# A change to a kernel

A Trainium2 kernel in raw Bass. Each change is traced through the code before it is run; then its result is given, and at the end why.

## The inputs

From the reference program:

~~~python
kernel_name = 'mk_gps_d1_gnn_r8_58dd70'
~~~

The reference program's inputs, by name, type and shape:

~~~text
x: float32 [1250, 1024]
src: int32 [40000]
dst: int32 [40000]
edge_weight: float32 [40000]
L0_gnn_W: float32 [1024, 1024]
L0_gnn_b: float32 [1024]
L0_mix_W_qkv: float32 [1024, 3072]
L0_mix_b_qkv: float32 [3072]
L0_mix_W_proj: float32 [1024, 1024]
L0_mix_b_proj: float32 [1024]
L0_ffn_router_weight: float32 [8, 1024]
L0_ffn_ff_pre_act_weight: float32 [8, 512, 1024]
L0_ffn_gate_weight: float32 [8, 512, 1024]
L0_ffn_ff_post_act_weight: float32 [8, 1024, 512]
~~~

## The kernel

This version passes the check below. Parts that the changes do not touch are left out, as marked.

~~~python
from contextlib import ExitStack, contextmanager
import concourse.bass as bass
from concourse import mybir
F32 = mybir.dt.float32
FR = mybir.dt.float32r
BF16 = mybir.dt.bfloat16
I32 = mybir.dt.int32
ALU = mybir.AluOpType
ACT = mybir.ActivationFunctionType
X = mybir.AxisListType.X
T = 1250
TT = 125
NT = T // TT
D = 1024
HC = D // 128
SC = 512
NG = 8
HG = 2
PAIRS = 4
KVW = 129
AW = 130
QCUT = [0, 418, 834, 1250]
UNITS = 2 * NT + 3 * PAIRS
NE = 40000
EC = NE // TT
BC = 8
EB = BC * TT
NBLK = EC // BC
BPG = NBLK // HG
NB = NT * NT
CHUNK = 128
CG = 4
NCH = -(-((NE + NB * (CHUNK - 1)) // CHUNK) // 8) * 8
NGR = NCH // CG
GT0 = 3
GL = (NGR - 2) // (2 * NT - GT0) // 2
BW = 129
MAGIC = 1.5 * 2.0**23
NX = 8
DFF = 512
FC = DFF // 128
CAP = 391
CAPR = CAP + 1
CA = CAPR // 4
EPS = 1.1920929e-07
LNEPS = 1e-05
class Count:
    def __init__(self, engine, sem):
        self.engine, self.sem, self.n = engine, sem, 0
    def then(self, instruction):
        instruction.then_inc(self.sem, 1)
        self.n = self.n + 1
        self.engine.wait_ge(self.sem, self.n)
    @contextmanager
    def loop(self, it, times, per):
        start = self.n
        self.n = start + it * per
        self.used = 0
        before = self.n
        inner = Body(self, before, per)
        yield inner
        assert inner.k == per, f"the body raises its semaphore {inner.k} times"
        self.n = start + times * per
class Body:
    def __init__(self, count, base, per):
        self.count, self.base, self.k = count, base, 0
    def then(self, instruction):
        instruction.then_inc(self.count.sem, 1)
        self.k += 1
        self.count.engine.wait_ge(self.count.sem, self.base + self.k)
def build(nc, x, edges_n, edges_c, w_c, wmain, bqkv, bg, wr_t, wpre, wgate, wpost, out, debug=None):
    with ExitStack() as ctx:
        names = [0]
        def at(off, shape, dt, name):
            t = nc.alloc_sbuf_tensor_at(name, shape, dt, offset=BASE + off)
            size = 4 if dt != BF16 else 2
            for n in shape[1:]:
                size *= n
            assert BASE + off + size <= nc.sbuf_usable_end, (name, BASE + off + size - nc.sbuf_usable_end)
            return t
        def sem(name):
            return ctx.enter_context(nc.semaphore(name))
        def dram(name, shape, dt=F32):
            return nc.dram_tensor(name, shape, dt).ap()
        BASE = -(-nc.sbuf_base // 32) * 32
        A = 0
        SL = A + 81920
        RAW = SL + 32768
        WR = RAW + 16384
        RR = WR + NB * BW * 4 + 16
        RR = -(-RR // 32) * 32
        xt_hi = at(A, [128, HC, T], FR, "xt_hi")
        xt_lo = at(A + 40000, [128, HC, T], FR, "xt_lo")
        s0_hi = at(SL, [128, 8, SC], FR, "s0_hi")
        s0_lo = at(SL + 16384, [128, 8, SC], FR, "s0_lo")
        raw = at(RAW, [128, 8, SC], F32, "raw")
# ... lines 97 to 127 left out
        def take(nbytes):
            nonlocal o
            r = o
            o += -(-nbytes // 32) * 32
            return r
# ... lines 133 to 152 left out
        CST = o
# ... lines 154 to 156 left out
        RECO = o
        rec = at(take(EC * 16), [TT, EC, 4], F32, "rec")
        PKO = o
# ... lines 160 to 163 left out
        EBO = o
# ... lines 165 to 167 left out
        ohs = at(CST + 10752, [128, 2, CG, 128], F32, "ohs")
        assert NCH * 16 <= 6656 and CST + 14848 <= PKO
        mvt = at(EBO, [128, 2, CG, 128], F32, "mvt")
        y_hi = at(A, [TT, NT, D], FR, "y_hi")
# ... lines 172 to 183 left out
        MW = TT * NT * (NT + 1) // 2
# ... lines 185 to 206 left out
        P = ctx.enter_context(nc.psum_tensor("P", [128, 8, 512], F32))
# ... lines 208 to 261 left out
        ohd_ok = sem("ohd_ok")
        ohs_ok = sem("ohs_ok")
        mv_ok = sem("mv_ok")
        adj_sum = sem("adj_sum")
# ... lines 266 to 318 left out
        MOE = 8 * NG
# ... lines 320 to 333 left out
        def _(sp):
            def load_group(g, first=False):
                for p in range(4):
                    if not first:
                        sp.wait_ge(lo_ok, g * 8 + 2 * p - 6)
                    sp.dma_start(raw[:, 2 * p:2 * p + 2, :], wm_v[:, g, 2 * p:2 * p + 2, :]).then_inc(raw_in[p], 16)
            for c in range(2):
                sp.dma_start(xin[:, c, :], x_v[:, c, :]).then_inc(x_in[c], 16)
            load_group(0, first=True)
            with sp.Fori(1, NT // 2) as it:
                for c in range(2):
                    sp.wait_ge(tr_done, it * 2 + c - 1)
                    sp.dma_start(xin[:, c, :], x_v[:, it * 2 + c, :]).then_inc(x_in[c], 16)
            with sp.Fori(0, HG) as cg:
                for k in range(1, 4):
                    load_group(cg * 3 + k)
# ... lines 350 to 353 left out
            for g in range(2):
                with sp.Fori(0, NT // 2) as it:
                    for c in range(2):
                        sp.wait_ge(g_evac, it * 2 + (g * NT + c + 1))
# ... lines 358 to 367 left out
            for c in range(2):
                sp.dma_start(xt2[:, c, :], x_v[:, c, :]).then_inc(res_in[c], 16)
                sp.dma_start(at2[:, c, :], att_v[:, c, :]).then_inc(res_in[c], 16)
            with sp.Fori(0, NT // 2 - 1) as it:
                for c in range(2):
                    sp.wait_ge(x2_ok, it * 2 + c + 1)
# ... lines 374 to 389 left out
            def load_moe(e, k, src):
                for p in range(4):
                    sp.wait_ge(lo_ok, e * 24 + (MOE + 8 * k + 2 * p - 6))
                    sp.dma_start(raw[:, 2 * p:2 * p + 2, :], src[:, 2 * p:2 * p + 2, :]).then_inc(raw_in[p], 16)
# ... lines 394 to 398 left out
            load_moe(0, 2, wpost[:, 0, :, :])
            with sp.Fori(0, NX - 1) as e:
                load_moe(e + 1, 0, wpre[:, e + 1, :, :])
                sp.wait_ge(etr, e * 8 + 8)
# ... lines 403 to 424 left out
        def _(act):
# ... lines 426 to 429 left out
            act.dma_start(bkt_d.rearrange("(p c) -> p c", p=TT), bkt[:, :]).then_inc(bkt_st, 16)
            def split_hi(g, dst, first=False, src=None):
                for s in range(8):
                    act.wait_ge(raw_in[s // 2], g * 16 + 16)
                    if not first:
                        act.wait_ge(w_used, g * 8 + (s - 7))
                    act.copy(dst[:, s, :], raw[:, s, :]).then_inc(hi_ok, 1)
            split_hi(0, s0_hi, first=True)
            with act.Fori(0, NT // 2) as it:
                for c in range(2):
                    act.wait_ge(var_ok, it * 2 + (c + 1))
                    act.activation(rstd[:, 0:1], rstd[:, 1:2], ACT.Sqrt).then_inc(std_ok, 1)
                    act.wait_ge(tr_done, it * 2 + (c + 1))
                    act.copy(xt_hi[:, :, bass.ds(it * 250 + c * TT, TT)].rearrange("p (b h) t -> p b h t", b=2),
                             P[:, 2 * c:2 * c + 2, 0:500].rearrange("p b (h t) -> p b h t", h=4)).then_inc(hi_x, 1)
            act.wait_ge(gstep, 2)
            act.dma_start(hist_d.rearrange("(a b) -> a b", a=NT), hist10[:, :]).then_inc(hist_st, 16)
            act.wait_ge(hist_st, 16)
            act.dma_start(hist[:, :], hist_d.rearrange("(p o) -> p o", o=1)).then_inc(hist_in, 16)
            act.wait_ge(bkt_st, 16)
            act.wait_ge(gstep, 6)
            def load_rows(cg, b):
                act.wait_ge(br_free, cg * BPG + (b + 1))
                act.dma_start(br[:, b % 2, :],
                              bkt_d[bass.ds(cg * (BPG * EB) + b * EB, EB)].partition_broadcast(NB)).then_inc(br_in[b % 2], 16)
            with act.Fori(0, HG) as cg:
                act.wait_ge(bias_free, cg + 1)
                for k in range(2):
                    act.dma_start(bkv[:, k, :], bqkv[bass.ds(cg * SC + (k + 1) * D, SC)].partition_broadcast(TT)).then_inc(bias_in, 16)
                act.dma_start(bq[:, :], bqkv[bass.ds(cg * SC, SC)].rearrange("(j p) -> p j", p=128),
                              allow_slow_non_contiguous=True).then_inc(bias_in, 16)
                for i in range(NT):
                    act.wait_ge(kv_evac, cg * 20 + (i + 1))
                    if i >= 2:
                        act.wait_ge(phik_ok, cg * NT + (i - 1))
                    act.activation(e_b[0:TT, i % 2, :], t_b[0:TT, i % 2, :], ACT.Exp).then_inc(act_step, 1)
                    act.activation(t_b[0:TT, i % 2, :], t_b[0:TT, i % 2, :], ACT.Relu).then_inc(er, 1)
                    if i == NT - 2:
                        split_hi(cg * 3 + 1, s0_hi)
                load_rows(cg, 0)
                for i in range(NT):
                    if i >= 2:
                        load_rows(cg, i - 1)
                    if i == NT - 2:
                        split_hi(cg * 3 + 2, s0_hi)
                act.wait_ge(phik_ok, cg * NT + NT)
                act.wait_ge(bias_in, cg * 48 + 48)
                for q in range(3 * PAIRS):
                    j, n = q // 3, QCUT[q % 3 + 1] - QCUT[q % 3]
                    if q == 3 * PAIRS - 1:
                        split_hi(cg * 3 + 3, s0_hi)
                    act.wait_ge(proj, cg * UNITS + (2 * NT + q + 1))
                    if q >= 2:
                        act.wait_ge(phiq_ok, cg * 12 + (q - 1))
                    act.activation(e_b[:, q % 2, 0:n], P[:, q % 4, 0:n], ACT.Exp, bias=bq[:, j:j + 1]).then_inc(act_step, 1)
                    act.activation(t_b[:, q % 2, 0:n], P[:, q % 4, 0:n], ACT.Relu, bias=bq[:, j:j + 1]).then_inc(q_evac, 1)
                    if q + 9 < BPG:
                        load_rows(cg, q + 9)
            def weighted(p, n):
                for c in range(CG):
                    if c % 2 == 0:
                        act.wait_ge(ohd_ok, n * 2 + (1 + c // 2))
                        act.copy(mvt[:, p, c:c + 2, TT:TT + 2], rl[:, bass.ds(n * CG + c, 2), 2:4]).then_inc(act_step, 1)
                    act.activation(mvt[:, p, c, 0:TT], ohd[:, p, c, 0:TT], ACT.Copy,
                                   scale=rl[:, bass.ds(n * CG + c, 1), 2]).then_inc(mv_ok, 1)
            act.wait_ge(phiq_ok, 24)
            for n in range(2 * NT):
                act.wait_ge(proj, HG * UNITS + n + 1)
                if n >= 2:
                    act.wait_ge(y_st[n % 2], 16 * (n // 2))
                act.copy(t_b[0:TT, n % 2, :], P[0:TT, n % 4, :]).then_inc(g_evac, 1)
                if n == GT0 - 1:
                    for p in range(2):
                        weighted(p, p)
                if n >= GT0:
                    with act.Fori(0, GL) as it:
                        for p in range(2):
                            weighted(p, it * 2 + (2 * GL * (n - GT0) + 2 + p))
                if n == NT - 2:
                    split_hi(7, s0_hi)
            zv = ein_d.rearrange("(p r) (h n) -> p (r h) n", p=128 - 16, h=2)
            act.dma_start(zv, zero[0:112, None, :].broadcast_to([112, NX * CAPR // 112 * 2, SC])).then_inc(ein_zero, 16)
            act.wait_ge(nrm_ok, 1)
            act.activation(nrm[:, :, :], nrm[:, :, :], ACT.Sqrt).then_inc(nrm_sq, 1)
            act.wait_ge(nsc_ok, 1)
            act.wait_ge(w_used, 8 * NG)
            for j in range(NT):
                act.wait_ge(y_in[j % 4], 16 * (j // 4 + 1))
                act.activation(y_hi[:, j, :], yraw[:, j % 4, :], ACT.Copy, scale=nsc[:, 0, j:j + 1]).then_inc(yh_ok, 1)
            def adj_hi(i, h):
                act.copy(w_hi[:, 5 * h:5 * h + 5, :],
                         adj[:, bass.ds(i * (NT * BW) + h * (5 * BW), 5 * BW)].rearrange("p (j c) -> p j c", c=BW)[:, :, 0:TT]).then_inc(wh_ok, 1)
            for h in range(2):
                adj_hi(0, h)
            with act.Fori(0, NT) as i:
                act.wait_ge(var2, i + 1)
                act.activation(rstd[:, 0:1], rstd[:, 1:2], ACT.Sqrt).then_inc(std2, 1)
            with act.Fori(0, NT // 2) as it:
                for c in range(2):
                    act.wait_ge(tr2, it * 2 + (c + 1))
                    act.copy(h2t[:, c, :, :].rearrange("p (b h) t -> p b (h t)", b=2), P[:, 2 * c:2 * c + 2, 0:500]).then_inc(h2t_ok, 1)
            act.wait_ge(dmax_ok, 1)
            act.activation(small["pr"][:, :, :], small["pr"][:, :, :], ACT.Exp).then_inc(exp_ok, 1)
            with act.Fori(0, NT // 2) as it:
                for c in range(2):
                    act.wait_ge(vb_mm, it * 2 + (c + 1))
                    act.copy(vb[:, :, bass.ds(it * 250 + c * TT, TT)].rearrange("p (b e) t -> p b e t", b=2),
                             P[0:TT, 2 * c:2 * c + 2, 0:500].rearrange("p b (e t) -> p b e t", e=4)).then_inc(vb_ok, 1)
            def split_moe(e, k, dst):
                for s in range(8):
                    act.wait_ge(raw_in[s // 2], e * 48 + 16 * (NG + k + 1))
                    if k == 0:
                        act.wait_ge(w_used, e * 24 + (MOE - 24 + s + 1 + 0))
                    else:
                        act.wait_ge(w_used, e * 24 + (MOE - 24 + 8 * k + s + 1))
                    act.copy(dst[:, s, :], raw[:, s, :]).then_inc(hi_ok, 1)
            def ex_split_hi(e1):
                for h in range(HC):
                    act.wait_ge(etr, e1 * 8 + (h + 1))
                    act.copy(ex_hi[:, h, :], P[:, h % 2, 0:CAPR]).then_inc(exh, 1)
            act.wait_ge(lg_evac, NT)
            act.wait_ge(vb_mm, NT)
            split_moe(0, 0, s0_hi)
            act.wait_ge(ein_st, 16 * 2 * NT)
            act.wait_ge(cs_mm, NX)
            split_moe(0, 1, s1_hi)
            split_moe(0, 2, s2_hi)
            ex_split_hi(0)
            def swiglu(e):
                for m in range(FC):
                    act.wait_ge(pg_mm, e * FC + (m + 1))
                    if m >= 2:
                        act.wait_ge(gf_ok, e * FC + (m - 1))
                    act.activation(sg[:, m % 2, :], P[:, 4 + m % 2, 0:CAPR], ACT.Silu).then_inc(sg_ok, 1)
                    act.wait_ge(gf_ok, e * FC + (m + 1))
                    act.copy(g_hi[:, m, :], gf[:, m % 2, :]).then_inc(gh_ok, 1)
            def results(e):
                for u in range(0, 8, 2):
                    act.wait_ge(dn_mm, e * 8 + (u + 1))
                    act.wait_ge(eo_st[u % 4], e * 32 + 16 * (u // 4))
                    act.copy(eo[:, u % 4, :], P[0:CA, 6 + u % 2, :]).then_inc(eo_ok, 1)
            with act.Fori(0, NX - 1) as e:
                swiglu(e)
                split_moe(e + 1, 0, s0_hi)
                split_moe(e + 1, 1, s1_hi)
                ex_split_hi(e + 1)
# ... lines 576 to 579 left out
        def _(pool):
# ... lines 581 to 607 left out
            for c in range(2):
                pool.wait_ge(scat[c], 16)
            with pool.Fori(0, NBLK // 2) as it:
                for c in range(2):
                    pool.wait_ge(rs_ok, it * 2 + (c + 1))
# ... lines 613 to 620 left out
            pool.dma_start(rl[:, :, :], rec_d.rearrange("(p k) f -> p k f", p=128)).then_inc(rl_in, 16)
            with pool.Fori(0, NT // 2) as it:
                for c in range(2):
                    pool.wait_ge(res_in[c], it * 32 + 32)
# ... lines 625 to 651 left out
        def _(dve):
            v = nc.vector
            steps = Count(dve, dve_step)
            def floor_div(dst, src, by, add=0.0):
                steps.then(v.tensor_scalar(dst, src, 1.0 / by, add / by - 0.498, ALU.mult, ALU.add))
                steps.then(v.tensor_scalar(dst, dst, MAGIC, MAGIC, ALU.add, ALU.subtract))
# ... lines 658 to 672 left out
            def split_lo(g, hi, lo):
                for s in range(8):
                    dve.wait_ge(hi_ok, g * 8 + (s + 1))
                    v.tensor_tensor(lo[:, s, :], raw[:, s, :], hi[:, s, :].bitcast(F32), ALU.subtract).then_inc(lo_ok, 1)
            def normalize(st, src, dst, var, std, n):
                for h in range(2):
                    ins = v.bn_stats(stats[:, h, :], src[:, h * SC:(h + 1) * SC])
                st.then(ins)
                v.memset(rstd[:, 0:1], 0.0)
                st.then(v.bn_aggr(mv[:, :], stats[:, :, :]))
                v.tensor_scalar(rstd[:, 1:2], mv[:, 1:2], LNEPS, None, ALU.add).then_inc(var, 1)
                dve.wait_ge(std, n)
                st.then(v.reciprocal(rstd[:, 0:1], rstd[:, 0:1]))
                return v.tensor_scalar(dst, src, mv[:, 0:1], rstd[:, 0:1], ALU.subtract, ALU.mult)
            with dve.Fori(0, NT // 2) as it, steps.loop(it, NT // 2, 6) as st:
                for c in range(2):
                    dve.wait_ge(x_in[c], it * 16 + 16)
# ... lines 690 to 692 left out
                    v.tensor_tensor(xt_lo[:, :, sl].rearrange("p (b h) t -> p b h t", b=2),
                                    P[:, 2 * c:2 * c + 2, 0:500].rearrange("p b (h t) -> p b h t", h=4),
                                    xt_hi[:, :, sl].bitcast(F32).rearrange("p (b h) t -> p b h t", b=2),
                                    ALU.subtract).then_inc(lo_x, 1)
            split_lo(0, s0_hi, s0_lo)
            dve.wait_ge(graph_mm, 1)
            steps.then(v.tensor_tensor(hq[:, :, :], P[0:80, 7, 0:80].rearrange("p (a b) -> p a b", a=8), mask80[:, :, :], ALU.mult))
# ... lines 700 to 718 left out
            def places(cg, b, st):
                dve.wait_ge(br_in[b % 2], cg * (8 * BPG) + 16 * (b // 2 + 1))
                v.tensor_scalar(oht[:, :], br[:, b % 2, :], iotap[0:NB, 0:1], None, ALU.is_equal).then_inc(br_free, 1)
                dve.wait_ge(br_free, cg * BPG + (b + 3))
                dve.wait_ge(graph_mm, cg * BPG + (GM0 + b))
                st.then(v.tensor_tensor_scan(sm[:, :], oht[:, :], oht[:, :], carry[:, 0:1], ALU.add, ALU.max))
                st.then(v.tensor_copy(carry[:, :], sm[:, EB - 1:EB]))
                v.scalar_tensor_tensor(out=sm[:, :], in0=sm[:, :], scalar=base1[:, 0:1], in1=oht[:, :],
                                       op0=ALU.add, op1=ALU.mult).then_inc(sm_ok, 1)
            def records(cg, b, st):
                c = b % 2
                dve.wait_ge(graph_mm, cg * BPG + (GM0 + b + 1))
                pos = P[0:TT, 7, 256:256 + BC]
                st.then(v.tensor_scalar(pk[:, 0, :], pos, 1.0 / CHUNK, -0.498, ALU.mult, ALU.add))
                st.then(v.tensor_scalar(pk[:, 0, :], pk[:, 0, :], MAGIC, MAGIC, ALU.add, ALU.subtract))
                st.then(v.scalar_tensor_tensor(out=pk[:, 1, :], in0=pk[:, 0, :], scalar=-float(CHUNK), in1=pos,
                                               op0=ALU.mult, op1=ALU.add))
                dve.wait_ge(scat[c], cg * (8 * BPG * BC) + (16 + 16 * BC * (b // 2)))
                st.then(v.scalar_tensor_tensor(out=idx[:, c, :], in0=pk[:, 1, :], scalar=float(NCH), in1=pk[:, 0, :],
                                               op0=ALU.mult, op1=ALU.add))
                v.tensor_copy(rs[:, c, :, :], rec[:, bass.ds(cg * (BPG * BC) + b * BC, BC), :]).then_inc(rs_ok, 1)
            def attention(cg, j, st):
                for gg in range(5):
# ... lines 742 to 746 left out
                    st.then(v.reciprocal(z, z))
                    if gg == 0 and j >= 2:
                        dve.wait_ge(sa_st[j % 2], cg * 32 + 16)
                    for t in range(2):
# ... lines 751 to 753 left out
                    ins.then_inc(at_evac, 1)
            with dve.Fori(0, HG) as cg, steps.loop(cg, HG, 2 * BPG + 4 * BPG + 2 * 20) as st:
                dve.wait_ge(bias_in, cg * 48 + 48)
                for i in range(NT):
# ... lines 758 to 765 left out
                    if i == NT - 2:
                        split_lo(cg * 3 + 1, s0_hi, s0_lo)
                for i in range(NT):
                    dve.wait_ge(proj, cg * UNITS + (NT + i + 1))
# ... lines 770 to 772 left out
                                    bkv[:, 1, :].rearrange("p (j c) -> p j c", j=PAIRS), ALU.add).then_inc(kv_evac, 1)
                    if i == 0:
                        dve.wait_ge(er, cg * NT + NT)
                        v.scalar_tensor_tensor(out=phik[:, NT - 1, :], in0=e_b[0:TT, (NT - 1) % 2, :], scalar=1.0,
                                               in1=t_b[0:TT, (NT - 1) % 2, :], op0=ALU.min, op1=ALU.add).then_inc(phik_ok, 1)
                    if i >= 2:
                        if i >= 3:
                            records(cg, i - 3, st)
                        places(cg, i - 2, st)
                    if i == NT - 2:
                        split_lo(cg * 3 + 2, s0_hi, s0_lo)
                dve.wait_ge(kv_mm, cg * NT + NT)
                for h in range(2):
                    for a in range(2):
                        r = slice(64 * a, 64 * a + 64)
                        src = P[r, 4 + h, 0:2 * KVW].rearrange("p (j c) -> p j c", j=2)
                        v.tensor_copy(kvblk[r, 2 * h:2 * h + 2, 64 * a:64 * a + 64], src[:, :, 64 * a:64 * a + 64]).then_inc(kvblk_ok, 1)
                        v.tensor_copy(kvblk[r, 2 * h:2 * h + 2, 128 + a:129 + a], src[:, :, 128:129]).then_inc(kvblk_ok, 1)
                for q in range(3 * PAIRS):
                    j, a = q // 3, QCUT[q % 3]
                    n = QCUT[q % 3 + 1] - a
                    if q == 3 * PAIRS - 1:
                        split_lo(cg * 3 + 3, s0_hi, s0_lo)
                    dve.wait_ge(q_evac, cg * 12 + (q + 1))
                    if q % 3 == 0 and j >= 2:
                        dve.wait_ge(at_mm, cg * 20 + 5 * (j - 1))
                    ins = v.scalar_tensor_tensor(out=phiq[:, j % 2, a:a + n], in0=e_b[:, q % 2, 0:n], scalar=1.0,
                                                 in1=t_b[:, q % 2, 0:n], op0=ALU.min, op1=ALU.add)
                    ins.then_inc(phiq_ok, 1)
                    records(cg, q + 7, st)
                    places(cg, q + 8, st)
                    if q % 3 == 0 and j >= 1:
                        attention(cg, j - 1, st)
                records(cg, BPG - 1, st)
                attention(cg, PAIRS - 1, st)
                for c in range(2):
                    dve.wait_ge(sa_st[c], cg * 32 + 32)
                v.memset(mv[:, :], 0.0).then_inc(bias_free, 1)
            step = NB * BW // 4
            for k in range(4):
                v.memset(adj[:, k * step:(k + 1) * step], 0.0)
            v.memset(rstd[:, 0:1], 0.0).then_inc(adj_sum, 2 * CG)
            dve.wait_ge(rl_in, 16)
            def one_hots(p, n, k):
                a, oh, done = ((1, ohd, ohd_ok), (0, ohs, ohs_ok))[k // 2]
                h = k % 2
                v.tensor_tensor(oh[:, p, 2 * h:2 * h + 2, 0:TT], iota[:, None, :].broadcast_to([128, 2, TT]),
                                rl[:, bass.ds(n * CG + 2 * h, 2), a:a + 1].broadcast_to([128, 2, TT]), ALU.is_equal).then_inc(done, 1)
            def offsets(n):
                return nc.values_load_multi_w_load_instructions(offs[0:1, bass.ds(n * CG, 2 * CG)], engines=[dve.engine],
                                                                min_val=0, max_val=(NB - 1) * BW)[1]
            def add_blocks(p, n, at_, more=True):
                dve.wait_ge(ch_mm, n + 1)
                for c in range(CG):
                    blk = adj[:, bass.ds(at_[CG * p + c], BW)]
                    dve.wait_ge(adj_sum, n * CG + (2 * CG + c))
                    v.tensor_tensor(blk, blk, P[0:TT, 4 + 2 * p + c // 2, (c % 2) * BW:(c % 2 + 1) * BW], ALU.add).then_inc(adj_sum, 1)
                    if more:
                        one_hots(p, n + 2, c)
            for p in range(2):
                for k in range(4):
                    one_hots(p, p, k)
            for k in range(2 * NT - GT0):
                if k + GT0 == NT - 1:
                    split_lo(7, s0_hi, s0_lo)
                with dve.Fori(0, GL) as it:
                    at_ = offsets(it * 2 + 2 * GL * k)
                    for p in range(2):
                        add_blocks(p, it * 2 + (2 * GL * k + p), at_)
            at_ = offsets(NGR - 2)
            for p in range(2):
                add_blocks(p, NGR - 2 + p, at_, more=False)
            dve.wait_ge(adj_sum, NCH + 2 * CG)
            a4 = adj[:, :].rearrange("p (d s c) -> p d s c", d=NT, s=NT)
            v.tensor_reduce(nrm[:, 0, :], a4[:, :, :, TT].rearrange("p d s -> p s d"), X, ALU.add)
            v.tensor_reduce(nrm[:, 1, :], a4[:, :, :, TT + 1].rearrange("p d s -> p s d"), X, ALU.add)
            v.tensor_reduce(nrm[:, 2, :], a4[:, :, :, TT + 2], X, ALU.add)
            steps.then(v.tensor_reduce(nrm[:, 3, :], a4[:, :, :, TT + 3], X, ALU.add))
            for k in range(4):
                ins = v.tensor_scalar(nrm[:, k, :], nrm[:, k, :], 1.0 if k % 2 else 1e-30, None, ALU.max)
            ins.then_inc(nrm_ok, 1)
            dve.wait_ge(nrm_sq, 1)
            for k in range(2):
                steps.then(v.tensor_tensor(nsc[:, k, :], nrm[:, 2 * k, :], nrm[:, 2 * k + 1, :], ALU.mult))
            v.reciprocal(nsc[:, :, :], nsc[:, :, :]).then_inc(nsc_ok, 1)
            dve.wait_ge(nsc_ok, 1)
            for j in range(NT):
                dve.wait_ge(yh_ok, j + 1)
                v.scalar_tensor_tensor(out=y_lo[:, j, :], in0=yraw[:, j % 4, :], scalar=nsc[:, 0, j:j + 1],
                                       in1=y_hi[:, j, :].bitcast(F32), op0=ALU.mult, op1=ALU.subtract).then_inc(yl_ok, 1)
            def adj_lo(i, h, k):
                dve.wait_ge(wh_ok, k)
                v.tensor_tensor(w_lo[:, 5 * h:5 * h + 5, :],
                                adj[:, bass.ds(i * (NT * BW) + h * (5 * BW), 5 * BW)].rearrange("p (j c) -> p j c", c=BW)[:, :, 0:TT],
                                w_hi[:, 5 * h:5 * h + 5, :].bitcast(F32), ALU.subtract).then_inc(wl_ok, 1)
            for h in range(2):
                adj_lo(0, h, h + 1)
            def adj_hi_dve(i, h, k):
                dve.wait_ge(wh_free, k)
                v.tensor_copy(w_hi[:, 5 * h:5 * h + 5, :],
                              adj[:, bass.ds(i * (NT * BW) + h * (5 * BW), 5 * BW)].rearrange("p (j c) -> p j c", c=BW)[:, :, 0:TT]).then_inc(wh_ok, 1)
            dve.wait_ge(bg_in, 16)
            def residual(i, c, n_res, st):
                dve.wait_ge(agg_mm, n_res)
                st.then(v.scalar_tensor_tensor(out=gt2[:, c, :], in0=P[0:TT, 2 * c:2 * c + 2, :].rearrange("p b n -> p (b n)"),
                                               scalar=nsc[:, 1, bass.ds(i, 1)], in1=bgb[:, :], op0=ALU.mult, op1=ALU.add))
                dve.wait_ge(res_ok, n_res)
                v.scalar_tensor_tensor(out=xt2[:, c, :], in0=gt2[:, c, :], scalar=0.0, in1=xt2[:, c, :],
                                       op0=ALU.max, op1=ALU.add).then_inc(x2_ok, 1)
                dve.wait_ge(x2_ok, n_res)
                normalize(st, xt2[:, c, :], at2[:, c, :], var2, std2, n_res).then_inc(h2_ok, 1)
            with dve.Fori(0, NT // 2 - 1) as it, steps.loop(it, NT // 2 - 1, 8) as st:
                for c in range(2):
                    for h in range(2):
                        adj_hi_dve(it * 2 + (c + 1), h, it * 4 + (2 * c + h + 1))
                        adj_lo(it * 2 + (c + 1), h, it * 4 + (2 * c + h + 3))
                    residual(it * 2 + c, c, it * 2 + (c + 1), st)
            for h in range(2):
                adj_hi_dve(NT - 1, h, 2 * (NT - 2) + h + 1)
                adj_lo(NT - 1, h, 2 * (NT - 1) + h + 1)
            for c in range(2):
                residual(NT - 2 + c, c, NT - 1 + c, steps)
            s = small
            with dve.Fori(0, NT // 2) as it:
                for c in range(2):
                    dve.wait_ge(lg_mm, it * 2 + (c + 1))
                    v.tensor_copy(s["lg"][:, bass.ds(it * 2 + c, 1), :], P[0:TT, 4 + c, None, 0:NX]).then_inc(lg_evac, 1)
            dve.wait_ge(lg_evac, NT)
            def per_token(a):
                return a[:, :, None].broadcast_to([TT, NT, NX])
            def per_expert(a):
                return a[:, None, :].broadcast_to([TT, NT, NX])
# ... lines 905 to 927 left out
            for w, oh in (("wk1", "ohe1"), ("wk2", "ohe2")):
                steps.then(v.tensor_tensor(s["cand"][:, :, :], s[oh][:, :, :], per_token(s[w]), ALU.mult))
                steps.then(v.tensor_tensor(s["v"][:, :, :], s["v"][:, :, :], s["cand"][:, :, :], ALU.add))
            with dve.Fori(0, NT // 2) as it:
                for c in range(2):
                    for h in range(2):
# ... lines 934 to 939 left out
            dve.wait_ge(vb_ok, NT)
            with dve.Fori(0, NX // 2) as it:
                for c in range(2):
                    e = it * 2 + c
# ... lines 944 to 983 left out
            def ex_split_lo(e1):
                for h in range(HC):
                    dve.wait_ge(exh, e1 * 8 + (h + 1))
                    v.tensor_tensor(ex_lo[:, h, :], P[:, h % 2, 0:CAPR], ex_hi[:, h, :].bitcast(F32), ALU.subtract).then_inc(exl, 1)
            def moe_lo(e, k, hi, lo):
                for q in range(8):
                    dve.wait_ge(hi_ok, e * 24 + (MOE + 8 * k + q + 1))
                    v.tensor_tensor(lo[:, q, :], raw[:, q, :], hi[:, q, :].bitcast(F32), ALU.subtract).then_inc(lo_ok, 1)
            def swiglu(e, st):
                for m in range(FC):
                    dve.wait_ge(sg_ok, e * FC + (m + 1))
                    v.tensor_tensor(gf[:, m % 2, :], sg[:, m % 2, :], P[:, 2 + m % 2, 0:CAPR], ALU.mult).then_inc(gf_ok, 1)
                    dve.wait_ge(gh_ok, e * FC + (m + 1))
                    v.tensor_tensor(g_lo[:, m, :], gf[:, m % 2, :], g_hi[:, m, :].bitcast(F32), ALU.subtract).then_inc(gl_ok, 1)
            def results(e):
                for u in range(8):
                    dve.wait_ge(dn_mm, e * 8 + (u + 1))
                    if u >= 4:
                        dve.wait_ge(eo_st[u % 4], e * 32 + 16)
                    v.tensor_copy(eo[:, u % 4, :], P[0:CA, 6 + u % 2, :]).then_inc(eo_ok, 1)
                for c in range(4):
                    dve.wait_ge(eo_st[c], e * 32 + 32)
            moe_lo(0, 0, s0_hi, s0_lo)
            dve.wait_ge(ein_st, 16 * 2 * NT)
            dve.wait_ge(cs_mm, NX)
            moe_lo(0, 1, s1_hi, s1_lo)
            moe_lo(0, 2, s2_hi, s2_lo)
            ex_split_lo(0)
            with dve.Fori(0, NX - 1) as e:
                swiglu(e, None)
                moe_lo(e + 1, 0, s0_hi, s0_lo)
                moe_lo(e + 1, 1, s1_hi, s1_lo)
                ex_split_lo(e + 1)
                results(e)
                moe_lo(e + 1, 2, s2_hi, s2_lo)
            swiglu(NX - 1, None)
            results(NX - 1)
            for i in range(NT):
                c = i % 2
                dve.wait_ge(g1_in[c], 32 * (i // 2 + 1))
                dve.wait_ge(x2_in[c], 16 * (i // 2 + 1))
                steps.then(v.scalar_tensor_tensor(out=x2t[:, c, :], in0=r1t[:, c, :], scalar=s["wk1"][:, i:i + 1], in1=x2t[:, c, :],
                                                  op0=ALU.mult, op1=ALU.add))
                v.scalar_tensor_tensor(out=x2t[:, c, :], in0=r2t[:, c, :], scalar=s["wk2"][:, i:i + 1], in1=x2t[:, c, :],
                                       op0=ALU.mult, op1=ALU.add).then_inc(o_ok, 1)
        @block.tensor
        def _(pe):
            mm = nc.tensor.matmul
            def three(out, lh, ll, rh, rl_, first, last):
                mm(out, lh, rh, start=first, stop=False)
                mm(out, lh, rl_, start=False, stop=False)
                return mm(out, ll, rh, start=False, stop=last)
            pe.wait_ge(const_ok, 9)
            with pe.Fori(0, NT // 2) as it:
                for c in range(2):
                    pe.wait_ge(xn_ok, it * 2 + (c + 1))
                    for h in range(HC):
                        ins = nc.tensor.transpose(P[:, 2 * c + h // 4, (h % 4) * TT:(h % 4 + 1) * TT],
                                                  xin[:, c, h * 128:(h + 1) * 128], ident[0:TT, 0:TT])
                    ins.then_inc(tr_done, 1)
                    pe.wait_ge(lo_x, it * 2 + (c + 1))
            pe.wait_ge(ohb_ok, 2)
            for k in range(EC // 8):
                ins = mm(P[0:80, 7, 0:80], oh_d[:, 8 * k:8 * k + 8, :].rearrange("p a b -> p (a b)"),
                         oh_s[:, 8 * k:8 * k + 8, :].rearrange("p a b -> p (a b)"), start=(k == 0), stop=(k == EC // 8 - 1))
            ins.then_inc(graph_mm, 1)
            pe.wait_ge(gstep, 1)
            mm(P[0:NT, 7, 128:128 + NT], sel80[:, :], hs[:, :], start=True, stop=True).then_inc(graph_mm, 1)
            pe.wait_ge(gstep, 3)
            mm(P[0:NB, 7, 160:161], upper[:, :], nch[:, 0:1], start=True, stop=True).then_inc(graph_mm, 1)
            pe.wait_ge(gstep, 4)
            mm(P[0:1, 6, 0:NCH], ones[0:NB, 0:1], ge[:, :], start=True, stop=True).then_inc(graph_mm, 1)
            pe.wait_ge(gstep, 6)
            def positions(cg, b):
                pe.wait_ge(sm_ok, cg * BPG + (b + 1))
                for c in range(BC):
                    ins = mm(P[0:TT, 7, 256 + c:257 + c], sm[:, c * TT:(c + 1) * TT], ones[0:NB, 0:1], start=True, stop=True)
                ins.then_inc(graph_mm, 1)
            def row_tile(out, i, g, first, last):
                for s in range(8):
                    if first:
                        pe.wait_ge(lo_ok, g * 8 + (s + 1))
                    ins = three(out, xt_hi[:, s, i * TT:(i + 1) * TT], xt_lo[:, s, i * TT:(i + 1) * TT],
                                s0_hi[:, s, :], s0_lo[:, s, :], s == 0, s == 7)
                    if last and s < 7:
                        ins.then_inc(w_used, 1)
                return ins
            def kv_tile(cg, i):
                pe.wait_ge(kv_evac, cg * 20 + (NT + i + 1))
                pe.wait_ge(phik_ok, cg * NT + (i + 1))
                if i == 0:
                    pe.wait_ge(at_evac, cg * 20 + 1)
                for j in range(PAIRS):
                    ins = mm(P[:, 4 + j // 2, (j % 2) * KVW:(j % 2 + 1) * KVW], phik[:, i, j * 128:(j + 1) * 128],
                             vt[:, i % 2, j, :], start=(i == 0 and j % 2 == 0), stop=(i == NT - 1), skip_group_check=True)
                ins.then_inc(kv_mm, 1)
            def attend(cg, j):
                pe.wait_ge(phiq_ok, cg * 12 + 3 * (j + 1))
                if j == 0:
                    pe.wait_ge(kvblk_ok, cg * 8 + 8)
                for gg in range(5):
                    u = 5 * j + gg
                    if u >= 2:
                        pe.wait_ge(at_evac, cg * 20 + u)
                    for t in range(2):
                        i = 2 * gg + t
                        ins = mm(P[0:TT, 4 + u % 2, t * AW:(t + 1) * AW], phiq[:, j % 2, i * TT:(i + 1) * TT],
                                 kvblk[:, j, :], start=True, stop=True)
                    ins.then_inc(at_mm, 1)
            with pe.Fori(0, HG) as cg:
                for i in range(NT):
                    if i >= 4:
                        pe.wait_ge(kv_evac, cg * 20 + (i - 3))
                    ins = row_tile(P[0:TT, i % 4, :], i, cg * 3, i == 0, i == NT - 1)
                    ins.then_inc(proj, 1)
                    if i == NT - 1:
                        pe.wait_ge(proj, cg * UNITS + (i + 1))
                        pe.nop().then_inc(w_used, 1)
                for i in range(NT):
                    pe.wait_ge(kv_evac, cg * 20 + (NT + i - 3))
                    ins = row_tile(P[0:TT, (NT + i) % 4, :], i, cg * 3 + 1, i == 0, i == NT - 1)
                    ins.then_inc(proj, 1)
                    if i == NT - 1:
                        pe.wait_ge(proj, cg * UNITS + (NT + i + 1))
                        pe.nop().then_inc(w_used, 1)
                    if i >= 1:
                        kv_tile(cg, i - 1)
                    if i >= 3:
                        positions(cg, i - 3)
                kv_tile(cg, NT - 1)
                for q in range(3 * PAIRS):
                    j, a = q // 3, QCUT[q % 3]
                    n = QCUT[q % 3 + 1] - a
                    if q < 4:
                        pe.wait_ge(kv_evac, cg * 20 + (2 * NT - 3 + q))
                    else:
                        pe.wait_ge(q_evac, cg * 12 + (q - 3))
                    for s in range(8):
                        if q == 0:
                            pe.wait_ge(lo_ok, cg * 24 + (16 + s + 1))
                        ins = three(P[:, q % 4, 0:n], s0_hi[:, s, j * 128:(j + 1) * 128], s0_lo[:, s, j * 128:(j + 1) * 128],
                                    xt_hi[:, s, a:a + n], xt_lo[:, s, a:a + n], s == 0, s == 7)
                        if q == 3 * PAIRS - 1 and s < 7:
                            ins.then_inc(w_used, 1)
                    ins.then_inc(proj, 1)
                    if q == 3 * PAIRS - 1:
                        pe.wait_ge(proj, cg * UNITS + UNITS)
                        pe.nop().then_inc(w_used, 1)
                    positions(cg, q + 7)
                    if q % 3 == 0 and j >= 1:
                        attend(cg, j - 1)
                positions(cg, BPG - 1)
                attend(cg, PAIRS - 1)
            def chunk_group(p, n):
                pe.wait_ge(ohs_ok, n * 2 + 2)
                pe.wait_ge(adj_sum, n * CG + CG)
                for c in range(CG):
                    pe.wait_ge(mv_ok, n * CG + (c + 1))
                    b, a = 4 + 2 * p + c // 2, (c % 2) * BW
                    mm(P[0:TT, b, a:a + TT + 2], ohs[:, p, c, 0:TT], mvt[:, p, c, 0:TT + 2], start=True, stop=True)
                    ins = mm(P[0:TT, b, a + TT + 2:a + BW], ohd[:, p, c, 0:TT], mvt[:, p, c, TT:TT + 2], start=True, stop=True)
                ins.then_inc(ch_mm, 1)
            for n in range(2 * NT):
                g, i = n // NT, n % NT
                if n >= 4:
                    pe.wait_ge(g_evac, n - 3)
                ins = row_tile(P[0:TT, n % 4, :], i, 6 + g, i == 0, i == NT - 1)
                ins.then_inc(proj, 1)
                if i == NT - 1:
                    pe.wait_ge(proj, HG * UNITS + n + 1)
                    pe.nop().then_inc(w_used, 1)
                if n >= GT0:
                    with pe.Fori(0, GL) as it:
                        for p in range(2):
                            chunk_group(p, it * 2 + (2 * GL * (n - GT0) + p))
            for p in range(2):
                chunk_group(p, NGR - 2 + p)
            def aggregate(c, it, h0):
                for j in range(NT):
                    pe.wait_ge(yl_ok, j + 1)
                    if j % 5 == 0:
                        pe.wait_ge(wl_ok, it * 4 + (2 * c + j // 5 + 1))
                    for h in range(2):
                        ins = three(P[0:TT, 2 * c + h, :], w_hi[:, j, :], w_lo[:, j, :], y_hi[:, j, h * SC:(h + 1) * SC],
                                    y_lo[:, j, h * SC:(h + 1) * SC], j == 0, j == NT - 1)
                    if j == 4:
                        ins.then_inc(wh_free, 1)
                ins.then_inc(agg_mm, 1)
            pe.wait_ge(g_evac, 2 * NT)
            with pe.Fori(0, NT // 2) as it:
                for c in range(2):
                    if c == 0:
                        pass
                    aggregate(c, it, 0)
                    pe.wait_ge(agg_mm, it * 2 + (c + 1))
                    pe.nop().then_inc(wh_free, 1)
                    pe.wait_ge(x2_ok, it * 2 + c) if False else None
            pe.wait_ge(x2_ok, NT)
            pe.wait_ge(h2_in, 16)
            pe.wait_ge(wr_in, 16)
            for i in range(NT):
                c = i % 2
                for h in range(HC):
                    ins = nc.tensor.transpose(P[:, 2 * c + h // 4, (h % 4) * TT:(h % 4 + 1) * TT],
                                              h2a[:, i, h * 128:(h + 1) * 128], ident[0:TT, 0:TT])
                ins.then_inc(tr2, 1)
                pe.wait_ge(h2t_ok, i + 1)
                for h in range(HC):
                    ins = mm(P[0:TT, 4 + c, 0:NX], h2t[:, c, h, :], wrt[:, h, :], start=(h == 0), stop=(h == HC - 1))
                ins.then_inc(lg_mm, 1)
                pe.wait_ge(lg_evac, i + 1)
            with pe.Fori(0, NT // 2) as it:
                for c in range(2):
                    pe.wait_ge(diag_ok, it * 2 + (c + 1))
                    for h in range(2):
                        ins = mm(P[0:TT, 2 * c + h, 0:500], ones[0:TT, 0:TT], diag[:, c, 4 * h:4 * h + 4, :].rearrange("p a b -> p (a b)"),
                                 start=True, stop=True)
                    ins.then_inc(vb_mm, 1)
                    pe.wait_ge(vb_ok, it * 2 + (c + 1))
            with pe.Fori(0, NX // 2) as it:
                for c in range(2):
                    at_ = 0
                    for i in range(NT):
                        pe.wait_ge(cmp_ok, it * 20 + (c * NT + i + 1))
                        for j in range(i + 1):
                            ins = mm(P[0:TT, 6, bass.ds(it * 2 + (c + j * NX), 1)], cmpm[:, c, at_ + j * TT:at_ + (j + 1) * TT],
                                     onesb[0:TT, 0:1], start=(i == 0), stop=(i == NT - 1), skip_group_check=True)
                        at_ += (i + 1) * TT
                    ins.then_inc(cs_mm, 1)
            def transposes(e1):
                pe.wait_ge(rows_in, e1 * 16 + 16)
                for h in range(HC):
                    if h >= 2:
                        pe.wait_ge(exl, e1 * 8 + (h - 1))
                    for a in range(4):
                        ins = nc.tensor.transpose(P[:, h % 2, a * CA:(a + 1) * CA], rows[:, a, h * 128:(h + 1) * 128], ident[0:CA, 0:CA])
                    ins.then_inc(etr, 1)
            def up(e):
                for m in range(FC):
                    ms = slice(m * 128, (m + 1) * 128)
                    if m >= 2:
                        pe.wait_ge(gf_ok, e * FC + (m - 1))
                    for k, (hi, lo) in enumerate(((s0_hi, s0_lo), (s1_hi, s1_lo))):
                        for h in range(HC):
                            if m == 0:
# ... lines 1229 to 1231 left out
                            ins = three(P[:, 2 + 2 * k + m % 2, 0:CAPR], hi[:, h, ms], lo[:, h, ms], ex_hi[:, h, :], ex_lo[:, h, :],
                                        h == 0, h == HC - 1)
                            if m == FC - 1 and not (k == 1 and h == HC - 1):
                                ins.then_inc(w_used, 1)
                    ins.then_inc(pg_mm, 1)
# ... lines 1237 to 1253 left out
            transposes(0)
            with pe.Fori(0, NX - 1) as e:
                up(e)
                transposes(e + 1)
# ... lines 1258 to 1260 left out
def kernel(x, src, dst, edge_weight, L0_gnn_W, L0_gnn_b, L0_mix_W_qkv, L0_mix_b_qkv, L0_mix_W_proj, L0_mix_b_proj,
# ... lines 1262 to 1287 left out
    args = [nc.dram_tensor(k, a.shape, mybir.dt.from_np(a.dtype), kind="ExternalInput").ap() for k, a in arrays.items()]
    out = nc.dram_tensor("out", [T, D], F32, kind="ExternalOutput").ap()
# ... lines 1290 to 1293 left out
~~~

## The check

Each version is built for the chip and then run in the instruction-level simulator with its race detector on. The run must end, and the outputs must be finite and agree with the reference within bounds. A version can fail by a data race, a semaphore race, a deadlock, NaN or inf, wrong values, a read of memory that it has not written, or a refusal by the build. The simulator fills memory that was never written with NaN and refuses most reads of bytes that still belong to an earlier tile.

## Change 1, to the kernel above

~~~diff
--- before.py
+++ after.py
@@ -494,6 +494,12 @@
                                    scale=rl[:, bass.ds(n * CG + c, 1), 2]).then_inc(mv_ok, 1)
             act.wait_ge(phiq_ok, 24)
             for n in range(2 * NT):
+                if n >= GT0:
+                    with act.Fori(0, GL) as it:
+                        for p in range(2):
+                            weighted(p, it * 2 + (2 * GL * (n - GT0) + 2 + p))
+                if n == NT - 1:
+                    split_hi(7, s0_hi)
                 act.wait_ge(proj, HG * UNITS + n + 1)
                 if n >= 2:
                     act.wait_ge(y_st[n % 2], 16 * (n // 2))
@@ -501,12 +507,6 @@
                 if n == GT0 - 1:
                     for p in range(2):
                         weighted(p, p)
-                if n >= GT0:
-                    with act.Fori(0, GL) as it:
-                        for p in range(2):
-                            weighted(p, it * 2 + (2 * GL * (n - GT0) + 2 + p))
-                if n == NT - 2:
-                    split_hi(7, s0_hi)
             zv = ein_d.rearrange("(p r) (h n) -> p (r h) n", p=128 - 16, h=2)
             act.dma_start(zv, zero[0:112, None, :].broadcast_to([112, NX * CAPR // 112 * 2, SC])).then_inc(ein_zero, 16)
             act.wait_ge(nrm_ok, 1)
@@ -833,7 +833,7 @@
                 for k in range(4):
                     one_hots(p, p, k)
             for k in range(2 * NT - GT0):
-                if k + GT0 == NT - 1:
+                if k + GT0 == NT:
                     split_lo(7, s0_hi, s0_lo)
                 with dve.Fori(0, GL) as it:
                     at_ = offsets(it * 2 + 2 * GL * k)
@@ -1059,7 +1059,7 @@
                 for c in range(BC):
                     ins = mm(P[0:TT, 7, 256 + c:257 + c], sm[:, c * TT:(c + 1) * TT], ones[0:NB, 0:1], start=True, stop=True)
                 ins.then_inc(graph_mm, 1)
-            def row_tile(out, i, g, first, last):
+            def row_tile(out, i, g, first, last, between=None):
                 for s in range(8):
                     if first:
                         pe.wait_ge(lo_ok, g * 8 + (s + 1))
@@ -1067,6 +1067,8 @@
                                 s0_hi[:, s, :], s0_lo[:, s, :], s == 0, s == 7)
                     if last and s < 7:
                         ins.then_inc(w_used, 1)
+                    if between:
+                        between(s)
                 return ins
             def kv_tile(cg, i):
                 pe.wait_ge(kv_evac, cg * 20 + (NT + i + 1))
@@ -1135,9 +1137,9 @@
                 positions(cg, BPG - 1)
                 attend(cg, PAIRS - 1)
             def chunk_group(p, n):
-                pe.wait_ge(ohs_ok, n * 2 + 2)
                 pe.wait_ge(adj_sum, n * CG + CG)
                 for c in range(CG):
+                    pe.wait_ge(ohs_ok, n * 2 + (1 + c // 2))
                     pe.wait_ge(mv_ok, n * CG + (c + 1))
                     b, a = 4 + 2 * p + c // 2, (c % 2) * BW
                     mm(P[0:TT, b, a:a + TT + 2], ohs[:, p, c, 0:TT], mvt[:, p, c, 0:TT + 2], start=True, stop=True)
@@ -1147,15 +1149,15 @@
                 g, i = n // NT, n % NT
                 if n >= 4:
                     pe.wait_ge(g_evac, n - 3)
-                ins = row_tile(P[0:TT, n % 4, :], i, 6 + g, i == 0, i == NT - 1)
+                def between(s, n=n):
+                    if n >= GT0 and 1 <= s <= 2 * GL:
+                        k = 2 * GL * (n - GT0) + s - 1
+                        chunk_group(k % 2, k)
+                ins = row_tile(P[0:TT, n % 4, :], i, 6 + g, i == 0, i == NT - 1, between)
                 ins.then_inc(proj, 1)
                 if i == NT - 1:
                     pe.wait_ge(proj, HG * UNITS + n + 1)
                     pe.nop().then_inc(w_used, 1)
-                if n >= GT0:
-                    with pe.Fori(0, GL) as it:
-                        for p in range(2):
-                            chunk_group(p, it * 2 + (2 * GL * (n - GT0) + p))
             for p in range(2):
                 chunk_group(p, NGR - 2 + p)
             def aggregate(c, it, h0):
~~~

### Trace

1. The hunks, in order.
 - ACT gnn loop: the `weighted` Fori and `split_hi(7)` move above the `proj` wait and the t_b copy. The split moves from n == 8 to n == 9. Touches mvt, rl, ohd, s0_hi, raw; mv_ok, hi_ok, w_used, g_evac.
 - DVE: `split_lo(7)` moves from k = 6 to k = 7.
 - PE `row_tile`: a `between(s)` call follows each slice.
 - `chunk_group`: `ohs_ok` is awaited per c with `n * 2 + (1 + c // 2)`.
 - PE gnn loop: chunk groups run statically inside the row tile, for s in 1..2*GL, instead of in a Fori after it. Banks 4..7 beside banks 0..3.

2. Constants. NB = 100, and (40000 + 12700)//128 = 411, so NCH = 416 and NGR = 104. GL = 102//17//2 = 3, so 2*GL = 6 and s runs over 1..6. Tile n handles k = 6(n-3) + s - 1: n = 3 gives 0..5, n = 9 gives 36..41, n = 19 gives 96..101. The tail does 102 and 103. Every group appears once and in order. The old p came from `it * 2 + p`, with an even base, so `k % 2` is the same p.

3. Does nesting spoil the projection's accumulation? Row tile n accumulates in bank n % 4. A chunk group starts in `4 + 2 * p + c // 2`, which is 4..7. The Trainium skill (PSUM) says that a start clears written-bits only in the bank of its output and the quadrants written, so the open sum in banks 0..3 keeps its bits. `aggregate` likewise holds two groups open in banks 2c and 2c+1 with no skip flag. Within a chunk bank, the four matmuls are all single-shot, so clearing bits harms no later add.

4. Is `ins` still the right instruction? In `row_tile` the name is local. `ins.then_inc(w_used, 1)` is attached before `between(s)`, and `chunk_group` binds its own `ins`. At s = 7, between does nothing, and the returned instruction is the row's last matmul, which carries proj. The nop on w_used still follows the proj wait. The default `n=n` fixes the tile number.

5. The split ohs wait. `one_hots` with k = 2 and 3 writes ohs halves 0 and 1, incrementing ohs_ok once each; group n's half h brings it to 2n + h + 1. For n = 0: c = 0, 1 wait 1, c = 2, 3 wait 2. For n = 103: 207 and 208. The wait matches the half read by `ohs[:, p, c, 0:TT]`. Only DVE increments this semaphore, from one FIFO stream, so no other increment can meet the wait. For ohd, mv_ok at c follows ACT's wait on ohd_ok `n * 2 + (1 + c // 2)`, which covers that half.

6. Can a slot be overwritten early? mvt[p] for group n is written after ohd_ok 2n+1, which DVE gives in `add_blocks` of n-2, after `ch_mm` reached n-1. That count means group n-2's matmuls finished. ohs and ohd rewrites have the same guard. PSUM for group n waits adj_sum 4n+4; the start value 8 plus 4(n-1) from groups 0..n-2 equals it. Group 42: 172, met after group 40. All of these hold wherever the group sits in PE's stream.

7. Deadlock at the start? ACT at n = 2 waits proj of tile 2, copies, then does weighted 0 and 1. PE at n = 3 does s = 0 and s = 1, then group 0, which needs mv_ok 4. ACT proceeds to n = 3 and does weighted 2..7 before waiting for tile 3's proj. PE needs mv for groups 2..5 inside tile 3, and these come before ACT's proj wait. This is exactly the cycle the old ACT order would have made, and the move avoids it. Weighted 6 and 7 need one-hots from `add_blocks` 4 and 5, needing ch_mm 5 and 6, which PE gives at s = 5, 6 of the same tile. DVE's k = 0 trip covers groups 0..5. No cycle.

8. Evacuation. PE at tile 7 waits g_evac 4, the copy of tile 3. ACT reaches it after weighted 7 and proj of tile 3; tile 3 has finished by then in PE order. Tile 19 waits g_evac 16. ACT at n = 19 makes 98..103, where 102 and 103 need groups 100 and 101, in tile 19's s = 5, 6. ACT then waits proj of tile 19. The tail finds mv ready.

9. The weight change. ACT at n = 9 first makes 38..43, needing `add_blocks` 40 and 41 in DVE's k = 6 trip. Is DVE stuck in the split by then? No: `k + GT0 == NT` puts it before k = 7. With the old place before k = 6, DVE would have waited on hi_ok while ACT awaited its one-hots; the moved condition closes this. split_hi(7) waits w_used 49 + s: tile 9 gives 49..55 and the nop 56. The nop needs only PE's own proj.

10. Does tile 10 get its weights? It waits lo_ok 57..64, given by DVE before k = 7 after hi_ok 57..64. Group 42 at s = 1 needs mv of 42, made at ACT n = 9, and one-hots from group 40's trip. ACT then copies tile 9 and starts weighted 44, needing DVE's add of 42, which follows PE's group 42. All ordered.

11. Is s0_hi or s0_lo overwritten while read? Slice s of tile 9 is finished when its third matmul raises w_used, as the Trainium skill (TensorE) says matmuls complete in program order. ACT's copy waits for that count, and DVE's waits for hi_ok after it. The last slice is held by the nop behind the proj completion.

12. Raw for group 7: the printed load rule waits lo_ok from 50, long met. Its call lies in omitted lines. Before the change the split stood after copy 8 and before copy 9; now it also stands before copy 9, so g_evac is 9 in both cases and no store-side dependence is newly closed.

13. t_b slots: the `y_st` wait moves with the copy, directly before it. SP's store waits g_evac n+1, still one per copy in order. weighted touches mvt, not t_b. mvt's sharing with e_b is covered by `act.wait_ge(phiq_ok, 24)`, which remains ahead of the loop.

14. Bank sharing: PE writes bank n % 4 and ACT reads the finished bank; with ACT copying later, tile n+4 still waits for `g_evac, n - 3`. DVE reads banks 4..7 after ch_mm. Operands and dtypes are unchanged, so no new legality question arises.

15. Weighing: no fault was found. The riskiest new access is PE's chunk group inside tile n reading mvt that ACT must produce before tile n is evacuated; it is closed by the weighted loop standing ahead of `act.wait_ge(proj, HG * UNITS + n + 1)`, with the split hand-over at k = 7 as its companion. The forecast is a pass.

Verdict before the run: it passes the check (chance of passing: 90 in 100).

### Result

The version passed the check.

## Why change 1 passed

A near version deadlocked:

~~~text
DeadlockException: Deadlock detected!
simulate(): machine quiescent with 15 timeline(s) still parked — deadlock:
  Core 0: ACT waits for PE, PE waits for ACT.
  The program has branches, so an instruction said to be still to come may never run.
  Core 0: ACT is stuck at I-1309 (EventSemaphore, just before kernel.py:500): proj (Sem129) is 67 and must be >= 68. PE I-12355 (Matmult, kernel.py:1035) would add 1, but comes 58 instructions after I-12279, where PE is stuck; 16 more instructions would add to it.
[cut]
~~~

From that version to this one:

~~~diff
--- before.py
+++ after.py
@@ -495,4 +495,10 @@
             act.wait_ge(phiq_ok, 24)
             for n in range(2 * NT):
+                if n >= GT0:
+                    with act.Fori(0, GL) as it:
+                        for p in range(2):
+                            weighted(p, it * 2 + (2 * GL * (n - GT0) + 2 + p))
+                if n == NT - 1:
+                    split_hi(7, s0_hi)
                 act.wait_ge(proj, HG * UNITS + n + 1)
                 if n >= 2:
@@ -502,10 +508,4 @@
                     for p in range(2):
                         weighted(p, p)
-                if n >= GT0:
-                    with act.Fori(0, GL) as it:
-                        for p in range(2):
-                            weighted(p, it * 2 + (2 * GL * (n - GT0) + 2 + p))
-                if n == NT - 2:
-                    split_hi(7, s0_hi)
             zv = ein_d.rearrange("(p r) (h n) -> p (r h) n", p=128 - 16, h=2)
             act.dma_start(zv, zero[0:112, None, :].broadcast_to([112, NX * CAPR // 112 * 2, SC])).then_inc(ein_zero, 16)
@@ -834,5 +834,5 @@
                     one_hots(p, p, k)
             for k in range(2 * NT - GT0):
-                if k + GT0 == NT - 1:
+                if k + GT0 == NT:
                     split_lo(7, s0_hi, s0_lo)
                 with dve.Fori(0, GL) as it:
~~~

Nesting the chunk groups inside the row tile makes proj of tile n depend on the weighted blocks. PE raises proj for tile 3 only after groups 0..5, and `pe.wait_ge(mv_ok, n * CG + (c + 1))` holds each group. ACT makes groups 0 and 1 after copy 2. In this version it makes 2..7 at n = 3, ahead of `act.wait_ge(proj, HG * UNITS + n + 1)`.

The near version has the same PE order but runs `weighted` after that wait and the copy. Its message shows proj at 67 with 68 wanted. Since HG * UNITS is 64, that is n = 3, and the 16 further instructions that would add to proj fit tiles 4..19. The part of the message shown names no semaphore for PE; group 2 waiting for mv_ok 9 is likely. In the kernel before the change the ACT order was safe, because PE raised proj before its chunk Fori.

The early blocks close no new cycle. Weighted 6 and 7 need one-hots from `add_blocks` 4 and 5, which follow PE's groups 4 and 5 within tile 3.

The split moves too. At n = 9 ACT makes 38..43 before `split_hi(7, s0_hi)`, so DVE must finish its k = 6 trip (36..41) before waiting on hi_ok; `if k + GT0 == NT` gives that. The rule, that a wait must not precede the work its producer needs, comes from the code and the message.

On a chip. No chip run of this version is shown, and a pass in the simulator leaves that open.

The trace in hindsight. The forecast was right. Step 7 decided it: it found the very cycle the near version met, at tile 3, and the moved loop that removes it. Steps 8 to 10 carry this through tiles 9, 10 and 19, and their counts hold: 38..43, 98..103, w_used 49..56, lo_ok 57..64. Step 13's claim that mvt shares space with e_b rests on left-out lines, and step 12's call of the group 7 load is left out as well. The pass settles these for the simulator only. The old split place before k = 6 together with the new ACT order, judged a deadlock in step 9, was not run.

To carry over. When work is moved inside the producer step whose completion another engine awaits, check that this engine supplies the inner work's inputs before that wait, for the first trip and for the trip where the weight split falls.
